# A change to a kernel

A Trainium2 kernel in raw Bass. Each change is traced through the code before it is run; then its result is given, and at the end why.

## The inputs

From the reference program:

~~~python
kernel_name = 'mk_adaln_ffn_d1_seqx_r4_ea4fd5'
_drawn_inputs = setup_inputs
def setup_inputs(seed: int=0):
    np.random.seed(seed)
    _w = jnp.asarray
    def _rec_inputs():
        import jax
        import jax.numpy as jnp
        _rk = jax.random.key(seed)
        x = -0.000125 + 0.9999 * jax.random.normal(jax.random.fold_in(_rk, 1), (32, 64, 1024), jnp.float32)
        _lenS = 64 - jax.random.randint(jax.random.fold_in(_rk, 7), (32,), 0, max(1, 64 // 4) + 1, jnp.int32)
        _lenS2 = 64 - jax.random.randint(jax.random.fold_in(_rk, 8), (32,), 0, max(1, 64 // 4) + 1, jnp.int32)
        itok_B_0_7 = jax.random.randint(jax.random.fold_in(_rk, 11), (32,), 0, 8, jnp.int32)
        return (x, itok_B_0_7)
    x, itok_B_0_7 = _rec_inputs()
    def _L0_cond_setup():
        import jax, jax.numpy as jnp
        import numpy as np
        TOP_K = 2
        LANG_BIAS = 5.0
        SCALING = 32.0 / 16.0
        LANGUAGE_PAD_ID = -1
        key = jax.random.key(seed)
        ks = jax.random.split(key, 6)
        B, T, D, O, E, R = (4, 512, 1024, 1024, 8, 16)
        x = jax.random.normal(ks[0], (B, T, D), dtype=jnp.float32)
        language_ids = jax.random.randint(ks[1], (B,), 0, E).astype(jnp.int64)
        W = jax.random.normal(ks[2], (O, D), dtype=jnp.float32) * (1.0 / np.sqrt(D))
        Wr = jax.random.normal(ks[3], (E, D), dtype=jnp.float32) * (1.0 / np.sqrt(D))
        A = jax.random.normal(ks[4], (E, R, D), dtype=jnp.float32) * (1.0 / np.sqrt(D))
        Bm = jax.random.normal(ks[5], (O, R), dtype=jnp.float32) * 0.0
        Bm = jnp.broadcast_to(Bm, (E, O, R)) + jax.random.normal(ks[5], (E, O, R), dtype=jnp.float32) * 0.02
        return {'x': x, 'language_ids': language_ids, 'W': W, 'Wr': Wr, 'A': A, 'B': Bm}
    _L0_cond_all = _L0_cond_setup()
    _L0_cond_in = {k: v for k, v in _L0_cond_all.items() if k in ('W', 'Wr', 'A', 'B')}
    del _L0_cond_all
    def _L0_ffn_setup():
        import jax, jax.numpy as jnp
        import numpy as np
        OUT, IN, RANK = (1024, 1024, 256)
        B, T = (4, 1024)
        key = jax.random.key(seed)
        kx, ku, ks, kv = jax.random.split(key, 4)
        x = jax.random.normal(kx, (B, T, IN), dtype=jnp.float32)
        U = jax.random.normal(ku, (OUT, RANK), dtype=jnp.float32) / np.sqrt(OUT)
        S = jax.random.uniform(ks, (RANK,), dtype=jnp.float32, minval=0.1, maxval=10.0)
        S = jnp.sort(S)[::-1]
        V = jax.random.normal(kv, (IN, RANK), dtype=jnp.float32) / np.sqrt(IN)
        return {'x': x, 'U': U, 'S': S, 'V': V}
    _L0_ffn_all = _L0_ffn_setup()
    _L0_ffn_in = {k: v for k, v in _L0_ffn_all.items() if k in ('U', 'S', 'V')}
    del _L0_ffn_all
    return {'x': x, 'itok_B_0_7': itok_B_0_7, 'L0_cond_W': _L0_cond_in['W'], 'L0_cond_Wr': _L0_cond_in['Wr'], 'L0_cond_A': _L0_cond_in['A'], 'L0_cond_B': _L0_cond_in['B'], 'L0_ffn_U': _L0_ffn_in['U'], 'L0_ffn_S': _L0_ffn_in['S'], 'L0_ffn_V': _L0_ffn_in['V']}
def setup_inputs(seed=0):
    import zlib
    import numpy as np
    out = dict(_drawn_inputs(seed))
    spreads = {}
    factors = {'L0_cond_Wr': 4.052}
    for name, (base, spread) in spreads.items():
        noise = np.random.default_rng([zlib.crc32(name.encode()), seed]).standard_normal(out[name].shape)
        drawn = base * np.exp(spread * noise) if base else spread * noise
        out[name] = jnp.asarray(drawn.astype(out[name].dtype))
    for name, factor in factors.items():
        out[name] = (out[name] * factor).astype(out[name].dtype)
    return out
~~~

## The kernel

This version passes the check below. Parts that the changes do not touch are left out, as marked.

~~~python
from contextlib import ExitStack
import concourse.bass as bass
from concourse import mybir
F32 = mybir.dt.float32
F32R = mybir.dt.float32r
I32 = mybir.dt.int32
U32 = mybir.dt.uint32
ALU = mybir.AluOpType
ACT = mybir.ActivationFunctionType
LANG_BIAS = 5.0
SCALING = 32.0 / 16.0
def adaln_ffn(nc, xt, x, ids, VW, W, AW, B, U, S, out):
    P = 128
    TILES, _, DC, _ = xt.shape
    D = DC * P
    E = 8
    ER = AW.shape[2] - E
    R = ER // E
    OC, _, HQ = W.shape
    O = OC * P
    RANK = U.shape[1] * P
    MC = RANK // P
    BANK = 512
    HALF = D // BANK
    CPB = BANK // P
# ... lines 26 to 31 stand in the diff
    XR = 6
    GATE_STEPS = 7
    FINS = 4
    assert ER == P and O == D and DC == 2 * MH and RANK * 2 == BANK and COLS <= BANK
    x_v = x.rearrange("(g p) d -> g p d", p=P)
    out_v = out.rearrange("b t d -> (b t) d").rearrange("(g p) d -> g p d", p=P)
    with ExitStack() as ctx:
        def sb(name, shape, dt):
            return ctx.enter_context(nc.sbuf_tensor(name, shape, dt))
        def bank(name):
            return ctx.enter_context(nc.psum_tensor(name, [P, BANK], F32))
        def sem(name):
# ... lines 44 to 51 stand in the diff
        w_lo = sb("w_lo", [P, WRING, HQ], F32R)
# ... lines 53 to 64 stand in the diff
        bv_hi = sb("bv_hi", [P, RANK], F32R)
        bv_lo = sb("bv_lo", [P, RANK], F32R)
        ident = sb("ident", [P, P], F32)
# ... lines 68 to 76 left out
        etop = sb("etop", [P, 2], F32)
        esum = sb("esum", [P, 1], F32)
        rsum = sb("rsum", [P, 1], F32)
# ... lines 80 to 92 stand in the diff
            "p (j n) -> p j n", n=BANK)
        th = v_hi[:, :, :].rearrange("p c n -> p (c n)").rearrange("p (j n) -> p j n", n=BANK)
        tl = v_lo[:, :, :].rearrange("p c n -> p (c n)").rearrange("p (j n) -> p j n", n=BANK)
        pj = [bank("pj0"), bank("pj1")]
# ... lines 97 to 103 stand in the diff
        aw_load = sem("aw_load")
        b_load = sem("b_load")
        u_load = sem("u_load")
        s_load = sem("s_load")
        ids_load = sem("ids_load")
        xt_load = [sem(f"xt_load{j}") for j in range(XTR)]
        x_load = [sem(f"x_load{j}") for j in range(XR)]
        stored = [sem(f"stored{j}") for j in range(XR)]
# ... lines 112 to 116 left out
        w_lo_done = sem("w_lo_done")
# ... lines 118 to 121 left out
        aw_lo = sem("aw_lo")
        b_hi_done = sem("b_hi_done")
        b_lo_done = sem("b_lo_done")
        p_ready = sem("p_ready")
        p_hi = sem("p_hi")
        p_lo = sem("p_lo")
        us_hi_done = sem("us_hi_done")
        us_lo_done = sem("us_lo_done")
        bv_done = sem("bv_done")
        bv_hi_done = sem("bv_hi_done")
        bv_lo_done = sem("bv_lo_done")
# ... lines 133 to 138 stand in the diff
        gh_done = sem("gh_done")
# ... lines 140 to 146 stand in the diff
        sums_done = sem("sums_done")
        za_hi = sem("za_hi")
        za_lo = sem("za_lo")
        zb_hi = sem("zb_hi")
        zb_lo = sem("zb_lo")
# ... lines 152 to 157 left out
        fin_read = sem("fin_read")
# ... lines 159 to 161 left out
        LAST = TILES - 1
        PAIRS = TILES // 2
# ... lines 164 to 166 left out
        READS = 6
        ADDS = 3
        bank_a, bank_b, bank_c, bank_d = fin
# ... lines 170 to 173 left out
        def _(sp):
            def load_w(k):
                sp.dma_start(w_raw[:, k, :], W[k, :, :]).then_inc(w_load[k], 16)
            def load_xt(t):
                if t >= XTR:
                    sp.wait_ge(xt_lo, t - XTR + 1)
                sp.dma_start(xt_raw[:, t % XTR, :, :], xt[t, :, :, :]).then_inc(xt_load[t % XTR], 16)
            def load_x(t):
                if t >= XR:
                    sp.wait_ge(stored[t % XR], 16 * (t // XR))
                sp.dma_start(x_all[:, t % XR, :], x_v[t, :, :]).then_inc(x_load[t % XR], 16)
            def store_head(t):
                sp.wait_ge(end_read, HALF * t + HALF)
                sp.dma_start(out_v[t, :, :], x_all[:, t % XR, :]).then_inc(stored[t % XR], 16)
            def store_pair(p):
                sp.wait_ge(fin_read, READS * (p - 1) + 6)
                sp.dma_start(out_v[2 * p, :, :], x_all[:, (2 * p) % XR, :]).then_inc(stored[(2 * p) % XR], 16)
                sp.wait_ge(side_add, ADDS * (p - 1) + 3)
                sp.dma_start(out_v[2 * p + 1, :, :], x_all[:, (2 * p + 1) % XR, :]).then_inc(stored[(2 * p + 1) % XR], 16)
            first = RANK + P
            sp.dma_start(vw_raw[:, 0, 0:first], VW[0, :, 0:first]).then_inc(vw_load[0], 16)
            load_w(0)
            load_w(1)
            for k in range(2, OC):
                sp.dma_start(vw_raw[:, k, :], VW[k, :, :]).then_inc(vw_load[k], 16)
                load_w(k)
                if k == 2:
                    sp.dma_start(ids_i[:, :], ids).then_inc(ids_load, 16)
                if k == 4:
                    sp.dma_start(aw_raw[:, :, :], AW).then_inc(aw_load, 16)
# ... lines 204 to 227 stand in the diff
            sp.wait_ge(fin_read, READS * (p - 1) + 5)
            sp.wait_ge(side_add, ADDS * (p - 1) + 3)
            sp.dma_start(out_v[2 * p + 1, :, :], x_all[:, (2 * p + 1) % XR, :]).then_inc(stored[(2 * p + 1) % XR], 16)
            sp.wait_ge(fin_read, READS * (p - 1) + 6)
            sp.dma_start(out_v[2 * p, :, BANK:D], x_all[:, (2 * p) % XR, BANK:D]).then_inc(stored[(2 * p) % XR], 16)
            for n in range(5):
                t, lo, hi = ((LAST - 1, 0, BANK), (LAST - 1, BANK, D), (LAST, 0, BANK),
                             (LAST, BANK, BANK + BANK // 2), (LAST, BANK + BANK // 2, D))[n]
                sp.wait_ge(end_read, HEAD_PRODS + n + 1)
                sp.dma_start(out_v[t, :, lo:hi], x_all[:, t % XR, lo:hi]).then_inc(stored[t % XR], 16)
            for j in range(XR):
                n = len(range(j, TILES, XR)) + (2 if j == LAST % XR else 1 if j in ((LAST - 1) % XR, (LAST - 3) % XR) else 0)
                sp.wait_ge(stored[j], 16 * n)
        @block.gpsimd
        def _(pool):
            nc.gpsimd.memset(zeros[:, :].bitcast(F32), 0.0).then_inc(const, 1)
            nc.gpsimd.memset(ident[:, :], 0.0).then_inc(const, 1)
            pool.wait_ge(const, 2)
            nc.gpsimd.affine_select(out=ident[:, :], in_=ident[:, :], compare_op=ALU.not_equal, fill=1.0,
                                    base=0, pattern=[[-1, P]], channel_multiplier=1).then_inc(const, 1)
            for e in range(E):
# ... lines 249 to 256 stand in the diff
                if j == 3:
                    pool.wait_ge(tsum_done, 2)
                a, b = ((y[:, 0, BANK:], y[:, 0, 0:BANK]), (y[:, 1, BANK:], tsum[:, 0, :]),
                        (y[:, 1, BANK:], y[:, 0, BANK:]), (y[:, 1, 0:BANK], tsum[:, 1, :]))[j]
                nc.gpsimd.tensor_sub(tsum[:, j, :], a, b).then_inc(tsum_done, 1)
            def side(t, n, j):
                cols = slice(n * BANK, (n + 1) * BANK)
                pool.wait_ge(x_load[t % XR], 16 * (t // XR + 1))
                nc.gpsimd.tensor_add(x_all[:, t % XR, cols], x_all[:, t % XR, cols], ups[:, j, :]).then_inc(side_add, 1)
# ... lines 266 to 290 stand in the diff
                nc.tensor.matmul(dst, l_hi, r_hi, start=first, stop=False, skip_group_check=shared)
                nc.tensor.matmul(dst, l_hi, r_lo, start=False, stop=False, skip_group_check=shared)
                return nc.tensor.matmul(dst, l_lo, r_hi, start=False, stop=last, skip_group_check=shared)
# ... lines 294 to 296 left out
            def p_first():
                last = None
                pe.wait_ge(v_hi_done, 1)
                for m in range(MH):
# ... lines 301 to 304 left out
                    cols = slice(m * P, (m + 1) * P)
                    nc.tensor.matmul(p_dst(0, m), w_hi[:, 0, cols], v_hi[:, 0, :], start=False, stop=False,
                                     skip_group_check=True)
                pe.wait_ge(v_lo_done, 1)
                for m in range(MH):
                    cols = slice(m * P, (m + 1) * P)
                    nc.tensor.matmul(p_dst(0, m), w_hi[:, 0, cols], v_lo[:, 0, :], start=False, stop=False,
                                     skip_group_check=True)
                pe.wait_ge(w_lo_done, 1)
                for m in range(MH):
                    cols = slice(m * P, (m + 1) * P)
                    last = nc.tensor.matmul(p_dst(0, m), w_lo[:, 0, cols], v_hi[:, 0, :], start=False, stop=True,
                                            skip_group_check=True)
                last.then_inc(w_used, 1)
            def p_chunk(i):
                k, h = divmod(i, 2)
                pe.wait_ge(w_lo_done, i + 1)
                if h == 0:
                    pe.wait_ge(v_lo_done, k + 1)
                for m in range(MH):
                    cols = slice(m * P, (m + 1) * P)
                    last = triple(p_dst(h, m), w_hi[:, i % WRING, cols], w_lo[:, i % WRING, cols],
                                  v_hi[:, k, :], v_lo[:, k, :], False, True, shared=True)
                    if k == OC - 1 and m % 2 == 1:
# ... lines 329 to 357 stand in the diff
                triple(dst[:, :], zh[:, q, x, :], zl[:, q, x, :], y_hi, y_lo, first, last, shared=True).then_inc(prod, 1)
            def us(m, n):
                cols = slice(n * BANK, (n + 1) * BANK)
                return us_hi[:, m, cols], us_lo[:, m, cols]
# ... lines 362 to 368 left out
            def p1(p):
                pe.wait_ge(za_lo, p + 1)
                free_bank(p, 1, 4)
                product(p, bank_a, 0, *us(0, 0), True, False)
            def p6(p):
                pe.wait_ge(zb_lo, p + 1)
                free_bank(p, 2, 1)
                product(p, bank_b, 4, *t_of(1), True, True)
            def p7(p):
                free_bank(p, 3, 5)
                product(p, bank_c, 5, *t_of(2), True, False)
            def p5(p):
                free_bank(p, 4, 6)
                product(p, bank_d, 3, *t_of(0), True, False)
            def p2(p):
                pe.wait_ge(u_copied, p)
                product(p, bank_a, 1, *us(1, 0), False, True)
            def p4(p):
                pe.wait_ge(fin_read, READS * (p - 1) + 2)
                product(p, bank_c, 2, *t_of(3), False, True)
            def p3(p):
                pe.wait_ge(fin_read, READS * (p - 1) + 3)
                product(p, bank_d, 6, *us(1, 1), False, True)
            def first_part(p):
                if p == 1:
                    pe.wait_ge(tl_done, 2)
                p1(p)
                p6(p)
                p7(p)
                p5(p)
                p2(p)
# ... lines 400 to 409 stand in the diff
            def make_bv():
                pe.wait_ge(b_lo_done, 1)
                for c in range(OC):
# ... lines 413 to 455 stand in the diff
                nc.tensor.matmul(fin[n % FINS][:, :].rearrange("p (c n) -> p c n", c=CPB), zeros[:, :],
                                 zero_row, start=True, stop=True)
            p_first()
# ... lines 459 to 481 stand in the diff
            pe.wait_ge(fin_read, READS * (p - 1) + 4)
            expand(q, bank_a, 0, BANK, D)
            pe.wait_ge(zb_lo, PAIRS)
            pe.wait_ge(fin_read, READS * (p - 1) + 5)
            expand(q, bank_c, MC, 0, BANK)
            pe.wait_ge(fin_read, READS * (p - 1) + 6)
# ... lines 488 to 491 left out
        def _(act):
            def split_w(i):
# ... lines 494 to 502 left out
                nc.scalar.copy(w_hi[:, i % WRING, :], w_chunk(i)).then_inc(w_hi_done, 1)
            def split_v(k):
                act.wait_ge(vw_load[k], 16)
                nc.scalar.copy(v_hi[:, k, :], vw_raw[:, k, 0:RANK]).then_inc(v_hi_done, 1)
            def split_p(b):
                act.wait_ge(p_ready, b + 1)
                nc.scalar.copy(proj_hi[:, 2 * b:2 * b + 2, Z0:COLS],
# ... lines 510 to 518 stand in the diff
                nc.scalar.activation(y[:, m, :], u_raw[:, m, :], ACT.Copy, scale=s_col[:, m:m + 1]).then_inc(y_done, 1)
            def split_t(b):
                act.wait_ge(tsum_done, 2 * b + 2)
                nc.scalar.copy(th[:, 2 * b:2 * b + 2, :], tsum[:, 2 * b:2 * b + 2, :]).then_inc(th_done, 1)
            def zh_free(p):
                if p == 2:
                    act.wait_ge(end_prod, HEAD_PRODS)
# ... lines 526 to 543 stand in the diff
            def copy_u(p):
                act.wait_ge(prod, PRODS * (p - 1) + 1)
# ... lines 546 to 585 stand in the diff
            act.wait_ge(const, 3 + E)
            nc.scalar.activation(esum[:, :], iota_e[:, 0:1], ACT.Exp).then_inc(act_warm, 1)
            act.wait_ge(act_warm, 1)
            for i in range(2 * OC):
# ... lines 590 to 592 left out
                if i == OC:
                    act.wait_ge(aw_load, 16)
                    nc.scalar.copy(proj_hi[:, :, 0:Z0], aw_raw[:, :, :]).then_inc(aw_hi, 1)
                if i == OC + 2:
# ... lines 597 to 622 stand in the diff
            def split_w(i):
                if i == 0:
                    dve.wait_ge(w_first_hi, 1)
                dve.wait_ge(w_hi_done, i + 1)
                nc.vector.tensor_sub(w_lo[:, i % WRING, :], w_chunk(i),
                                     w_hi[:, i % WRING, :].bitcast(F32)).then_inc(w_lo_done, 1)
            def split_v(k):
                dve.wait_ge(v_hi_done, k + 1)
                nc.vector.tensor_sub(v_lo[:, k, :], vw_raw[:, k, 0:RANK], v_hi[:, k, :].bitcast(F32)).then_inc(v_lo_done, 1)
# ... lines 632 to 636 left out
            def split_us(m):
                dve.wait_ge(us_hi_done, m + 1)
                nc.vector.tensor_sub(us_lo[:, m, :], y[:, m, :], us_hi[:, m, :].bitcast(F32)).then_inc(us_lo_done, 1)
# ... lines 640 to 649 left out
            def gates_top(s):
# ... lines 651 to 661 left out
                nc.vector.tensor_tensor(chosen[:, :, :],
                                        iota_e[:, :].rearrange("p (o e) -> p o e", o=1).to_broadcast([P, 2, E]),
                                        top_i[:, 0:2].rearrange("p (j o) -> p j o", o=1).to_broadcast([P, 2, E]),
                                        ALU.is_equal).then_inc(gate_step, 1)
            def gates_apply(s):
                q = s % 2
                n = GATE_STEPS * s
                dve.wait_ge(exp_done, s + 1)
                nc.vector.reciprocal(rsum[:, :], esum[:, :]).then_inc(gate_step, 1)
                dve.wait_ge(gate_step, n + 4)
                nc.vector.tensor_tensor(pick[:, :, :], chosen[:, :, :],
                                        etop[:, :].rearrange("p (j o) -> p j o", o=1).to_broadcast([P, 2, E]),
                                        ALU.mult).then_inc(gate_step, 1)
# ... lines 675 to 708 stand in the diff
                                     zh[:, p % 2, 2:7, :].bitcast(F32)).then_inc(zb_lo, 1)
            def up(p, j):
                if j == 1:
                    dve.wait_ge(u_copied, p)
                dve.wait_ge(prod, PRODS * (p - 1) + j + 1)
                if p >= 2:
                    dve.wait_ge(side_add, ADDS * (p - 2) + 1 + j)
                if j == 2:
                    dve.wait_ge(fin_read, READS * (p - 1) + 1)
                nc.vector.tensor_add(ups[:, j, :], (bank_b if j == 1 else bank_c)[:, :], ups[:, j - 1, :]).then_inc(fin_read, 1)
            def residual(p, src, after, t, n):
                cols = slice(n * BANK, (n + 1) * BANK)
# ... lines 721 to 723 left out
            def xb1(p):
                residual(p, bank_d, 4, 2 * p + 1, 1)
            def xa0(p):
                residual(p, bank_a, 5, 2 * p, 0)
            def xb0(p):
                dve.wait_ge(side_add, ADDS * (p - 1) + 1)
                residual(p, bank_c, 6, 2 * p + 1, 0)
            def xa1(p):
                dve.wait_ge(side_add, ADDS * (p - 1) + 2)
                residual(p, bank_d, 7, 2 * p, 1)
            def residual_end(n, src, t, lo, hi):
# ... lines 735 to 776 stand in the diff
                if i % 2 == 0:
                    split_v(i // 2)
                split_w(i)
                if i == OC - 2:
                    make_target()
                if i == OC:
# ... lines 783 to 812 stand in the diff
            residual_end(HEAD_PRODS, bank_b, LAST - 1, 0, BANK)
            residual_end(HEAD_PRODS + 1, bank_a, LAST - 1, BANK, D)
            residual_end(HEAD_PRODS + 2, bank_c, LAST, 0, BANK)
            residual_end(HEAD_PRODS + 3, bank_d, LAST, BANK, BANK + BANK // 2)
            residual_end(HEAD_PRODS + 4, bank_b, LAST, BANK + BANK // 2, D)
def kernel(**inputs):
# ... lines 819 to 821 left out
    P = 128
    x = np.ascontiguousarray(inputs["x"])
    NB, SEQ, D = x.shape
    TILES, DC = NB * SEQ // P, D // P
    A, Wr, B, U, S, V = (np.asarray(inputs[n]) for n in
                         ("L0_cond_A", "L0_cond_Wr", "L0_cond_B", "L0_ffn_U", "L0_ffn_S", "L0_ffn_V"))
    E, R, _ = A.shape
    O, RANK = V.shape
    OC = O // P
    W = np.asarray(inputs["L0_cond_W"]).reshape(P, OC, D)
# ... lines 832 to 853 left out
~~~

## The check

Each version is built for the chip and then run in the instruction-level simulator with its race detector on. The run must end, and the outputs must be finite and agree with the reference within bounds. A version can fail by a data race, a semaphore race, a deadlock, NaN or inf, wrong values, a read of memory that it has not written, or a refusal by the build. The simulator fills memory that was never written with NaN and refuses most reads of bytes that still belong to an earlier tile.

## Change 1, to the kernel above

~~~diff
--- before.py
+++ after.py
@@ -26,6 +26,7 @@
     LOG = ER
     Z0 = ER + E
     COLS = ER + E + RANK
+    TCOLS = ER + E + P
     MH = HQ // P
     WRING = 4
     XTR = 4
@@ -44,8 +45,8 @@
             return ctx.enter_context(nc.semaphore(name))
         x_all = sb("x_all", [P, XR, D], F32)
         xt_raw = sb("xt_raw", [P, XTR, DC, P], F32)
-        xT_hi = sb("xT_hi", [P, 2, DC, P], F32R)
-        xT_lo = sb("xT_lo", [P, 2, DC, P], F32R)
+        xT_hi = sb("xT_hi", [P, XTR, DC, P], F32R)
+        xT_lo = sb("xT_lo", [P, XTR, DC, P], F32R)
         vw_raw = sb("vw_raw", [P, OC, RANK + HQ], F32)
         w_raw = sb("w_raw", [P, OC, HQ], F32)
         w_hi = sb("w_hi", [P, WRING, HQ], F32R)
@@ -53,12 +54,10 @@
         v_hi = sb("v_hi", [P, OC, RANK], F32R)
         v_lo = sb("v_lo", [P, OC, RANK], F32R)
         aw_raw = sb("aw_raw", [P, DC, ER + E], F32)
-        b_raw = sb("b_raw", [P, OC, ER], F32)
         b_hi = sb("b_hi", [P, OC, ER], F32R)
         b_lo = sb("b_lo", [P, OC, ER], F32R)
         proj_hi = sb("proj_hi", [P, DC, COLS], F32R)
         proj_lo = sb("proj_lo", [P, DC, COLS], F32R)
-        u_raw = sb("u_raw", [P, MC, O], F32)
         us_hi = sb("us_hi", [P, MC, O], F32R)
         us_lo = sb("us_lo", [P, MC, O], F32R)
         s_col = sb("s_col", [P, MC], F32)
@@ -80,13 +79,16 @@
         chosen = sb("chosen", [P, 2, E], F32)
         pick = sb("pick", [P, 2, E], F32)
         gate = sb("gate", [P, E], F32)
-        gh = sb("gh", [P, ER], F32)
-        ghT_hi = sb("ghT_hi", [P, P], F32R)
-        ghT_lo = sb("ghT_lo", [P, P], F32R)
-        z_sb = sb("z_sb", [P, RANK], F32)
+        gh = sb("gh", [P, 2, ER], F32)
+        ghT_hi = sb("ghT_hi", [P, 2 * P], F32R)
+        ghT_lo = sb("ghT_lo", [P, 2 * P], F32R)
+        z_sb = sb("z_sb", [P, 2, P], F32)
         zs = sb("zs", [P, 5, P], F32)
         zh = w_hi[:, :, :].rearrange("p c n -> p (c n)")[:, 0:2 * 7 * P].rearrange("p (q j n) -> p q j n", q=2, j=7)
         zl = w_lo[:, :, :].rearrange("p c n -> p (c n)")[:, 0:2 * 7 * P].rearrange("p (q j n) -> p q j n", q=2, j=7)
+        w_flat = w_raw[:, :, :].rearrange("p c n -> p (c n)")
+        b_raw = w_flat[:, 0:OC * ER].rearrange("p (c n) -> p c n", c=OC)
+        u_raw = w_flat[:, OC * ER:OC * ER + MC * O].rearrange("p (m o) -> p m o", m=MC)
         y = vw_raw[:, :, :].rearrange("p c n -> p (c n)")[:, 0:MC * O].rearrange("p (m o) -> p m o", m=MC)
         tsum = vw_raw[:, :, :].rearrange("p c n -> p (c n)")[:, MC * O:2 * MC * O].rearrange("p (j n) -> p j n", n=BANK)
         ups = vw_raw[:, :, :].rearrange("p c n -> p (c n)")[:, 2 * MC * O:2 * MC * O + 3 * BANK].rearrange(
@@ -97,7 +99,9 @@
         fin = [bank(f"fin{n}") for n in range(FINS)]
         gt = bank("gt")
         zt = bank("zt")
-        bv_ps = zt[:, RANK:2 * RANK]
+        gt_both = gt[:, 0:2 * P]
+        bv_ps = gt[:, RANK:2 * RANK]
+        zt_v = zt[:, :].rearrange("p (m t n) -> p m t n", m=MC, t=2)
         vw_load = [sem(f"vw_load{k}") for k in range(OC)]
         vw_rest_load = sem("vw_rest_load")
         w_load = [sem(f"w_load{k}") for k in range(OC)]
@@ -133,6 +137,7 @@
         xt_hi = sem("xt_hi")
         xt_lo = sem("xt_lo")
         pj_done = sem("pj_done")
+        xt_used = sem("xt_used")
         gate_step = sem("gate_step")
         dtop_ready = sem("dtop_ready")
         exp_done = sem("exp_done")
@@ -140,7 +145,6 @@
         gt_done = sem("gt_done")
         gt_hi = sem("gt_hi")
         gt_lo = sem("gt_lo")
-        z_done = sem("z_done")
         z_copied = sem("z_copied")
         zt_done = sem("zt_done")
         x22_copied = sem("x22_copied")
@@ -204,24 +208,27 @@
                 if k == 5:
                     load_xt(0)
                 if k == 6:
-                    sp.dma_start(b_raw[:, :, :], B).then_inc(b_load, 16)
-            load_xt(1)
+                    sp.wait_ge(w_lo_done, 4)
+                    sp.dma_start(b_raw, B).then_inc(b_load, 16)
+            for t in range(1, XTR):
+                load_xt(t)
             sp.dma_start(s_col[:, :], S).then_inc(s_load, 16)
-            sp.dma_start(u_raw[:, :, :], U).then_inc(u_load, 16)
-            for t in range(2, XTR):
-                load_xt(t)
+            sp.wait_ge(w_lo_done, 12)
+            sp.dma_start(u_raw, U).then_inc(u_load, 16)
             for t in range(XR):
                 load_x(t)
-            for s in range(TILES):
-                if s + XTR < TILES:
-                    load_xt(s + XTR)
-                if s >= 6 and s % 2 == 0:
-                    load_x(s)
-                    load_x(s + 1)
-                if s in (4, 5):
-                    store_head(s - 4)
-                if s >= 7 and s % 2 == 1:
-                    store_pair((s - 5) // 2)
+            for p in range(PAIRS):
+                if 2 * p >= XR:
+                    load_x(2 * p)
+                    load_x(2 * p + 1)
+                if 2 * p + XTR < TILES:
+                    load_xt(2 * p + XTR)
+                    load_xt(2 * p + 1 + XTR)
+                if p == 2:
+                    store_head(0)
+                    store_head(1)
+                if p >= 3:
+                    store_pair(p - 2)
             p = PAIRS - 2
             sp.wait_ge(fin_read, READS * (p - 1) + 4)
             sp.dma_start(out_v[2 * p, :, 0:BANK], x_all[:, (2 * p) % XR, 0:BANK]).then_inc(stored[(2 * p) % XR], 16)
@@ -249,8 +256,8 @@
                 nc.gpsimd.memset(iota_e[:, e:e + 1], float(e)).then_inc(const, 1)
             def split_x(t):
                 pool.wait_ge(xt_hi, t + 1)
-                nc.gpsimd.tensor_sub(xT_lo[:, t % 2, :, :], xt_raw[:, t % XTR, :, :],
-                                     xT_hi[:, t % 2, :, :].bitcast(F32)).then_inc(xt_lo, 1)
+                nc.gpsimd.tensor_sub(xT_lo[:, t % XTR, :, :], xt_raw[:, t % XTR, :, :],
+                                     xT_hi[:, t % XTR, :, :].bitcast(F32)).then_inc(xt_lo, 1)
             def make_tsum(j):
                 if j == 1:
                     pool.wait_ge(tsum_done, 1)
@@ -266,25 +273,22 @@
             split_x(0)
             split_x(1)
             split_x(2)
+            pool.wait_ge(gh_done, 2)
+            split_x(3)
             pool.wait_ge(y_done, 2)
-            make_tsum(0)
-            make_tsum(1)
-            split_x(3)
-            pool.wait_ge(gh_done, 3)
-            make_tsum(2)
-            make_tsum(3)
-            for t in range(4, 7):
-                split_x(t)
-            for p in range(1, PAIRS - 1):
-                pool.wait_ge(fin_read, READS * (p - 1) + 1)
-                side(2 * p + 1, 0, 1)
-                side(2 * p, 1, 1)
-                if 2 * p + 5 < TILES:
-                    split_x(2 * p + 5)
-                pool.wait_ge(fin_read, READS * (p - 1) + 3)
-                side(2 * p + 1, 1, 2)
-                if 2 * p + 6 < TILES:
-                    split_x(2 * p + 6)
+            for j in range(4):
+                make_tsum(j)
+            for p in range(1, PAIRS):
+                if p < PAIRS - 1:
+                    pool.wait_ge(gh_done, 2 * p + 2)
+                    split_x(2 * p + 2)
+                    split_x(2 * p + 3)
+                if p >= 2:
+                    pool.wait_ge(fin_read, READS * (p - 2) + 1)
+                    side(2 * p - 1, 0, 1)
+                    side(2 * p - 2, 1, 1)
+                    pool.wait_ge(fin_read, READS * (p - 2) + 3)
+                    side(2 * p - 1, 1, 2)
         @block.tensor
         def _(pe):
             def triple(dst, l_hi, l_lo, r_hi, r_lo, first, last, shared=False):
@@ -329,29 +333,54 @@
                         last.then_inc(p_ready, 1)
                 if k < OC - 1:
                     last.then_inc(w_used, 1)
-            def project(t, k):
-                q = t % 2
-                return triple(pj[q][:, 0:COLS], xT_hi[:, q, k, :], xT_lo[:, q, k, :],
-                              proj_hi[:, k, :], proj_lo[:, k, :], k == 0, k == DC - 1)
-            def transpose_gh(t):
-                pe.wait_ge(gh_done, t + 1)
-                nc.tensor.transpose(gt[:, 0:P], gh[:, :], ident[:, :]).then_inc(gt_done, 1)
-            def mix(t):
-                pe.wait_ge(gt_lo, t + 1)
-                triple(pj[t % 2][:, Z0:COLS], ghT_hi[:, :], ghT_lo[:, :], bv_hi[:, :], bv_lo[:, :],
-                       False, True, shared=True).then_inc(z_done, 1)
-            def transpose_z(t):
-                p = t // 2
-                pe.wait_ge(z_copied, t + 1)
-                if p >= 1 and t % 2 == 0:
+            def project(t):
+                q, r = t % 2, t % XTR
+                pe.wait_ge(xt_lo, t + 1)
+                if t >= 2:
+                    pe.wait_ge(gh_done, t - 1)
+                    pe.wait_ge(z_copied, t - 1)
+                for k in range(DC):
+                    if t == 0 and k == 0:
+                        pe.wait_ge(aw_lo, 1)
+                    if t == 0 and k % 2 == 0:
+                        pe.wait_ge(p_lo, k // 2 + 1)
+                    last = triple(pj[q][:, 0:TCOLS], xT_hi[:, r, k, :], xT_lo[:, r, k, :],
+                                  proj_hi[:, k, 0:TCOLS], proj_lo[:, k, 0:TCOLS], k == 0, k == DC - 1)
+                    if t == 2 and k == MH:
+                        mix(0)
+                last.then_inc(pj_done, 1)
+            def half_t(p):
+                r = (2 * p) % XTR
+                dst = zt_v[:, 1, :, :]
+                for k in range(DC):
+                    last = triple(dst, proj_hi[:, k, TCOLS:COLS], proj_lo[:, k, TCOLS:COLS],
+                                  xT_hi[:, r:r + 2, k, :], xT_lo[:, r:r + 2, k, :], k == 0, False, shared=True)
+                last.then_inc(xt_used, 1)
+            def zt_free(p):
+                if p >= 1:
                     pe.wait_ge(za_lo, p)
-                if p == 1 and t % 2 == 1:
+                if p == 1:
                     pe.wait_ge(zb_lo, 1)
                 if p >= 2:
                     pe.wait_ge(sums_done, 4 * (p - 1))
-                c = RANK * (t % 2)
+            def transposes(p):
+                pe.wait_ge(z_copied, 2 * p + 2)
+                for t in range(2):
+                    nc.tensor.transpose(zt_v[:, 0, t, :], z_sb[:, t, :], ident[:, :])
+                pe.wait_ge(gh_done, 2 * p + 2)
+                if p >= 1:
+                    pe.wait_ge(gt_lo, p)
+                for t in range(2):
+                    last = nc.tensor.transpose(gt[:, t * P:(t + 1) * P], gh[:, t, :], ident[:, :])
+                last.then_inc(gt_done, 1)
+            def mix(p):
+                if p == 0:
+                    pe.wait_ge(bv_lo_done, 1)
+                pe.wait_ge(gt_lo, p + 1)
                 for m in range(MC):
-                    last = nc.tensor.transpose(zt[:, c + m * P:c + (m + 1) * P], z_sb[:, m * P:(m + 1) * P], ident[:, :])
+                    cols = slice(m * P, (m + 1) * P)
+                    last = triple(zt[:, 2 * m * P:2 * (m + 1) * P], bv_hi[:, cols], bv_lo[:, cols],
+                                  ghT_hi[:, :], ghT_lo[:, :], False, True, shared=True)
                 last.then_inc(zt_done, 1)
             def product(p, dst, x, y_hi, y_lo, first, last):
                 q = p % 2
@@ -400,10 +429,8 @@
             def second_part(p):
                 p4(p)
                 p3(p)
-            def expand(q, dst, x, lo, hi, us_wait=False):
+            def expand(q, dst, x, lo, hi):
                 for m in range(MC):
-                    if us_wait:
-                        pe.wait_ge(us_lo_done, m + 1)
                     last = triple(dst[:, 0:hi - lo], zh[:, q, x + m, :], zl[:, q, x + m, :],
                                   us_hi[:, m, lo:hi], us_lo[:, m, lo:hi], m == 0, m == MC - 1)
                 last.then_inc(end_prod, 1)
@@ -413,43 +440,6 @@
                     last = triple(bv_ps, b_hi[:, c, :], b_lo[:, c, :], v_hi[:, c, :], v_lo[:, c, :],
                                   c == 0, c == OC - 1)
                 last.then_inc(bv_done, 1)
-            def step(s, gh_at=1, mix_at=4, z_later=False):
-                pe.wait_ge(xt_lo, s + 1)
-                if s >= 2:
-                    pe.wait_ge(z_copied, s - 1)
-                for k in range(DC):
-                    if s == 0 and k == 0:
-                        pe.wait_ge(aw_lo, 1)
-                    if s == 0 and k % 2 == 0:
-                        pe.wait_ge(p_lo, k // 2 + 1)
-                    last = project(s, k)
-                    if s >= 1 and k == gh_at:
-                        transpose_gh(s - 1)
-                    if s >= 1 and k == mix_at and k < DC - 1:
-                        if s == 1:
-                            pe.wait_ge(bv_lo_done, 1)
-                        mix(s - 1)
-                last.then_inc(pj_done, 1)
-                if s == 0:
-                    make_bv()
-                if s >= 1 and mix_at == DC - 1:
-                    mix(s - 1)
-                if s >= 1 and not z_later:
-                    transpose_z(s - 1)
-                if s == 2:
-                    pe.wait_ge(za_lo, 1)
-                    expand(0, bank_a, 0, 0, BANK, us_wait=True)
-                    transpose_z(1)
-                    expand(0, bank_b, 0, BANK, D)
-                if s == 3:
-                    pe.wait_ge(zb_lo, 1)
-                    expand(0, bank_c, MC, 0, BANK)
-                if s == 4:
-                    expand(0, bank_d, MC, BANK, D)
-                if s >= 5 and s % 2 == 1 and s < LAST:
-                    first_part((s - 3) // 2)
-                if s >= 6 and s % 2 == 0:
-                    second_part((s - 4) // 2)
             pe.wait_ge(const, 1)
             zero_row = zeros[:, :].rearrange("p (o n) -> p o n", o=1).to_broadcast([P, CPB, P])
             for n in range(7):
@@ -459,23 +449,33 @@
             for i in range(1, 2 * OC):
                 p_chunk(i)
             pe.wait_ge(const, 3)
-            step(0)
-            step(1, mix_at=5)
-            step(2, gh_at=5, mix_at=DC - 1, z_later=True)
-            for s in range(3, TILES):
-                step(s)
+            project(0)
+            make_bv()
+            project(1)
+            half_t(0)
+            transposes(0)
+            for p in range(1, PAIRS):
+                project(2 * p)
+                if p >= 3:
+                    second_part(p - 2)
+                project(2 * p + 1)
+                if p == 1:
+                    pe.wait_ge(us_lo_done, MC)
+                    pe.wait_ge(za_lo, 1)
+                    expand(0, bank_a, 0, 0, BANK)
+                    expand(0, bank_b, 0, BANK, D)
+                    pe.wait_ge(zb_lo, 1)
+                    expand(0, bank_c, MC, 0, BANK)
+                    expand(0, bank_d, MC, BANK, D)
+                else:
+                    first_part(p - 1)
+                zt_free(p)
+                transposes(p)
+                half_t(p)
+                mix(p)
             p = PAIRS - 2
             q = (PAIRS - 1) % 2
-            p1(p)
-            p6(p)
-            p7(p)
-            p5(p)
-            transpose_gh(LAST)
-            p2(p)
-            p4(p)
-            mix(LAST)
-            p3(p)
-            transpose_z(LAST)
+            second_part(p)
             pe.wait_ge(za_lo, PAIRS)
             pe.wait_ge(fin_read, READS * (p - 1) + 1)
             expand(q, bank_b, 0, 0, BANK)
@@ -510,9 +510,9 @@
                                fin[b][:, :].rearrange("p (c n) -> p c n", c=2)).then_inc(p_hi, 1)
             def split_x(t):
                 act.wait_ge(xt_load[t % XTR], 16 * (t // XTR + 1))
-                if t >= 2:
-                    act.wait_ge(pj_done, t - 1)
-                nc.scalar.copy(xT_hi[:, t % 2, :, :], xt_raw[:, t % XTR, :, :]).then_inc(xt_hi, 1)
+                if t >= XTR:
+                    act.wait_ge(xt_used, (t - XTR) // 2 + 1)
+                nc.scalar.copy(xT_hi[:, t % XTR, :, :], xt_raw[:, t % XTR, :, :]).then_inc(xt_hi, 1)
             def split_us(m):
                 nc.scalar.copy(us_hi[:, m, :], y[:, m, :]).then_inc(us_hi_done, 1)
             def make_y(m):
@@ -526,18 +526,15 @@
                 if p >= 3:
                     act.wait_ge(prod, PRODS * (p - 2))
             def split_za(p):
-                act.wait_ge(zt_done, 2 * p + 1)
+                act.wait_ge(zt_done, p + 1)
                 zh_free(p)
-                nc.scalar.copy(zh[:, p % 2, 0:MC, :], zt[:, 0:RANK].rearrange("p (m n) -> p m n", m=MC)).then_inc(za_hi, 1)
+                nc.scalar.copy(zh[:, p % 2, 0:MC, :], zt_v[:, :, 0, :]).then_inc(za_hi, 1)
             def split_zb_plain(p):
-                act.wait_ge(zt_done, 2 * p + 2)
-                nc.scalar.copy(zh[:, p % 2, MC:2 * MC, :],
-                               zt[:, RANK:2 * RANK].rearrange("p (m n) -> p m n", m=MC)).then_inc(zb_hi, 1)
+                nc.scalar.copy(zh[:, p % 2, MC:2 * MC, :], zt_v[:, :, 1, :]).then_inc(zb_hi, 1)
             def copy_x22(p):
-                act.wait_ge(zt_done, 2 * p + 2)
                 if p >= 2:
                     act.wait_ge(zb_lo, p)
-                nc.scalar.copy(zs[:, 0, :], zt[:, RANK + P:2 * RANK]).then_inc(x22_copied, 1)
+                nc.scalar.copy(zs[:, 0, :], zt_v[:, 1, 1, :]).then_inc(x22_copied, 1)
             def split_zb(p):
                 act.wait_ge(sums_done, 4 * (p - 1) + 4)
                 nc.scalar.copy(zh[:, p % 2, 2:7, :], zs[:, :, :]).then_inc(zb_hi, 1)
@@ -546,40 +543,37 @@
                 if p >= 2:
                     act.wait_ge(fin_read, READS * (p - 2) + 1)
                 nc.scalar.copy(ups[:, 0, :], bank_a[:, :]).then_inc(u_copied, 1)
-            def split_gh(t):
-                act.wait_ge(gt_done, t + 1)
-                nc.scalar.copy(ghT_hi[:, :], gt[:, 0:P]).then_inc(gt_hi, 1)
+            def split_gh(p):
+                act.wait_ge(gt_done, p + 1)
+                nc.scalar.copy(ghT_hi[:, :], gt_both).then_inc(gt_hi, 1)
             def copy_z(t):
-                act.wait_ge(z_done, t + 1)
-                nc.scalar.copy(z_sb[:, :], pj[t % 2][:, Z0:COLS]).then_inc(z_copied, 1)
+                act.wait_ge(pj_done, t + 1)
+                nc.scalar.copy(z_sb[:, t % 2, :], pj[t % 2][:, Z0:TCOLS]).then_inc(z_copied, 1)
             def exp_top(s):
                 act.wait_ge(dtop_ready, s + 1)
                 nc.scalar.activation(etop[:, :], dtop[:, :], ACT.Exp, accum_out=esum[:, :]).then_inc(exp_done, 1)
-            def step(s):
-                copy_z(s - 1)
-                if s % 2 == 1:
-                    split_za((s - 1) // 2)
-                    exp_top(s)
-                    if s >= 5:
-                        copy_u((s - 3) // 2)
-                    if s + 2 < TILES:
-                        split_x(s + 2)
-                    if s < LAST:
-                        split_gh(s)
-                elif s == 2:
-                    exp_top(s)
+            def pair(p):
+                split_za(p - 1)
+                if p == 1:
                     split_zb_plain(0)
-                    split_x(4)
-                    split_gh(s)
+                else:
+                    copy_x22(p - 1)
+                    split_zb(p - 1)
+                copy_z(2 * p)
+                exp_top(2 * p)
+                if p < PAIRS - 1:
+                    split_x(2 * p + 2)
+                if p == 1:
                     split_t(0)
+                copy_z(2 * p + 1)
+                exp_top(2 * p + 1)
+                if p >= 2:
+                    copy_u(p - 1)
+                if p < PAIRS - 1:
+                    split_x(2 * p + 3)
+                if p == 1:
                     split_t(1)
-                else:
-                    exp_top(s)
-                    copy_x22((s - 2) // 2)
-                    split_gh(s)
-                    split_zb((s - 2) // 2)
-                    if s + 2 < TILES:
-                        split_x(s + 2)
+                split_gh(p)
             first = RANK + P
             act.dma_start(vw_raw[:, 0, first:], VW[0, :, first:]).then_inc(vw_rest_load, 16)
             act.dma_start(vw_raw[:, 1, :], VW[1, :, :]).then_inc(vw_load[1], 16)
@@ -597,26 +591,30 @@
                     split_x(0)
                 if i == OC + 4:
                     act.wait_ge(b_load, 16)
-                    nc.scalar.copy(b_hi[:, :, :], b_raw[:, :, :]).then_inc(b_hi_done, 1)
+                    nc.scalar.copy(b_hi[:, :, :], b_raw).then_inc(b_hi_done, 1)
+                if i == OC + 6:
+                    split_x(1)
             for b in range(FINS):
                 split_p(b)
-            split_x(1)
+            copy_z(0)
             exp_top(0)
             split_x(2)
+            act.wait_ge(bv_done, 1)
+            nc.scalar.activation(bv_hi[:, :], bv_ps, ACT.Copy, scale=SCALING).then_inc(bv_hi_done, 1)
             act.wait_ge(s_load, 16)
             act.wait_ge(u_load, 16)
-            for m in range(MC):
-                make_y(m)
+            make_y(0)
+            copy_z(1)
+            exp_top(1)
+            make_y(1)
+            split_x(3)
             act.wait_ge(y_done, 2)
-            act.wait_ge(bv_done, 1)
-            nc.scalar.activation(bv_hi[:, :], bv_ps, ACT.Copy, scale=SCALING).then_inc(bv_hi_done, 1)
             split_gh(0)
             split_us(0)
             split_us(1)
-            for s in range(1, TILES):
-                step(s)
-            split_gh(LAST)
-            copy_z(LAST)
+            for p in range(1, PAIRS):
+                pair(p)
+            split_za(PAIRS - 1)
             split_zb_plain(PAIRS - 1)
         @block.vector
         def _(dve):
@@ -675,34 +673,34 @@
                 dve.wait_ge(gate_step, n + 6)
                 nc.vector.tensor_add(gate[:, :], pick[:, 0, :], pick[:, 1, :]).then_inc(gate_step, 1)
                 dve.wait_ge(gate_step, n + 7)
-                nc.vector.scalar_tensor_tensor(gh[:, :].rearrange("p (e r) -> p e r", e=E),
+                nc.vector.scalar_tensor_tensor(gh[:, q, :].rearrange("p (e r) -> p e r", e=E),
                                                pj[q][:, 0:ER].rearrange("p (e r) -> p e r", e=E), rsum[:, :],
                                                gate[:, :].rearrange("p (e o) -> p e o", o=1).to_broadcast([P, E, R]),
                                                ALU.mult, ALU.mult).then_inc(gh_done, 1)
-            def split_gh(t):
-                dve.wait_ge(gt_hi, t + 1)
-                nc.vector.tensor_sub(ghT_lo[:, :], gt[:, 0:P], ghT_hi[:, :].bitcast(F32)).then_inc(gt_lo, 1)
+            def split_gh(p):
+                dve.wait_ge(gt_hi, p + 1)
+                nc.vector.tensor_sub(ghT_lo[:, :], gt_both, ghT_hi[:, :].bitcast(F32)).then_inc(gt_lo, 1)
             def split_t(b):
                 dve.wait_ge(th_done, b + 1)
                 nc.vector.tensor_sub(tl[:, 2 * b:2 * b + 2, :], tsum[:, 2 * b:2 * b + 2, :],
                                      th[:, 2 * b:2 * b + 2, :].bitcast(F32)).then_inc(tl_done, 1)
             def split_za(p):
                 dve.wait_ge(za_hi, p + 1)
-                nc.vector.tensor_sub(zl[:, p % 2, 0:MC, :], zt[:, 0:RANK].rearrange("p (m n) -> p m n", m=MC),
+                nc.vector.tensor_sub(zl[:, p % 2, 0:MC, :], zt_v[:, :, 0, :],
                                      zh[:, p % 2, 0:MC, :].bitcast(F32)).then_inc(za_lo, 1)
             def split_zb_plain(p):
                 dve.wait_ge(zb_hi, p + 1)
-                nc.vector.tensor_sub(zl[:, p % 2, MC:2 * MC, :], zt[:, RANK:2 * RANK].rearrange("p (m n) -> p m n", m=MC),
+                nc.vector.tensor_sub(zl[:, p % 2, MC:2 * MC, :], zt_v[:, :, 1, :],
                                      zh[:, p % 2, MC:2 * MC, :].bitcast(F32)).then_inc(zb_lo, 1)
             def sums(p):
                 n = 4 * (p - 1)
                 dve.wait_ge(x22_copied, p)
-                nc.vector.tensor_add(zs[:, 1, :], zt[:, RANK:RANK + P], zs[:, 0, :]).then_inc(sums_done, 1)
+                nc.vector.tensor_add(zs[:, 1, :], zt_v[:, 0, 1, :], zs[:, 0, :]).then_inc(sums_done, 1)
                 dve.wait_ge(sums_done, n + 1)
-                nc.vector.tensor_sub(zs[:, 2, :], zs[:, 1, :], zt[:, 0:P]).then_inc(sums_done, 1)
+                nc.vector.tensor_sub(zs[:, 2, :], zs[:, 1, :], zt_v[:, 0, 0, :]).then_inc(sums_done, 1)
                 dve.wait_ge(sums_done, n + 2)
                 nc.vector.tensor_sub(zs[:, 3, :], zs[:, 0, :], zs[:, 2, :]).then_inc(sums_done, 1)
-                nc.vector.tensor_sub(zs[:, 4, :], zt[:, P:RANK], zs[:, 2, :]).then_inc(sums_done, 1)
+                nc.vector.tensor_sub(zs[:, 4, :], zt_v[:, 1, 0, :], zs[:, 2, :]).then_inc(sums_done, 1)
             def split_zb(p):
                 dve.wait_ge(zb_hi, p + 1)
                 nc.vector.tensor_sub(zl[:, p % 2, 2:7, :], zs[:, :, :],
@@ -735,42 +733,36 @@
                 dve.wait_ge(x_load[t % XR], 16 * (t // XR + 1))
                 dve.wait_ge(end_prod, n + 1)
                 nc.vector.tensor_add(x_all[:, t % XR, lo:hi], src[:, 0:hi - lo], x_all[:, t % XR, lo:hi]).then_inc(end_read, 1)
-            def step(s):
-                p = (s - 3) // 2
-                if s >= 5 and s % 2 == 1:
-                    split_zb(p)
-                gates_top(s)
-                gates_apply(s)
-                if s == 2:
+            def pair(p):
+                split_za(p - 1)
+                if p == 1:
+                    split_zb_plain(0)
+                    split_us(0)
+                    split_us(1)
+                else:
+                    sums(p - 1)
+                    split_zb(p - 1)
+                if p >= 3:
+                    xb0(p - 2)
+                    xa1(p - 2)
+                gates_top(2 * p)
+                gates_apply(2 * p)
+                gates_top(2 * p + 1)
+                gates_apply(2 * p + 1)
+                if p == 1:
                     residual_end(0, bank_a, 0, 0, BANK)
-                    split_zb_plain(0)
                     residual_end(1, bank_b, 0, BANK, D)
-                    split_gh(s)
                     split_t(0)
-                elif s == 3:
                     residual_end(2, bank_c, 1, 0, BANK)
-                    split_za(1)
-                    split_gh(s)
+                    residual_end(3, bank_d, 1, BANK, D)
+                    split_gh(p)
                     split_t(1)
-                elif s == 4:
-                    sums(1)
-                    split_gh(s)
-                    residual_end(3, bank_d, 1, BANK, D)
-                elif s == LAST:
-                    up(p, 1)
-                    up(p, 2)
-                elif s % 2 == 1:
-                    up(p, 1)
-                    up(p, 2)
-                    xb1(p)
-                    xa0(p)
-                    split_za(p + 1)
-                    split_gh(s)
                 else:
-                    sums((s - 2) // 2)
-                    split_gh(s)
-                    xb0(p)
-                    xa1(p)
+                    up(p - 1, 1)
+                    up(p - 1, 2)
+                    xb1(p - 1)
+                    xa0(p - 1)
+                    split_gh(p)
             dve.wait_ge(vw_load[0], 16)
             nc.vector.tensor_copy(w_hi[:, 0, 0:P], w_chunk(0)[:, 0:P]).then_inc(w_first_hi, 1)
             for i in range(2 * OC):
@@ -783,30 +775,23 @@
                     dve.wait_ge(aw_hi, 1)
                     nc.vector.tensor_sub(proj_lo[:, :, 0:Z0], aw_raw[:, :, :],
                                          proj_hi[:, :, 0:Z0].bitcast(F32)).then_inc(aw_lo, 1)
+            dve.wait_ge(b_hi_done, 1)
+            nc.vector.tensor_sub(b_lo[:, :, :], b_raw, b_hi[:, :, :].bitcast(F32)).then_inc(b_lo_done, 1)
             for b in range(FINS):
                 split_p(b)
-            dve.wait_ge(b_hi_done, 1)
-            nc.vector.tensor_sub(b_lo[:, :, :], b_raw[:, :, :], b_hi[:, :, :].bitcast(F32)).then_inc(b_lo_done, 1)
             dve.wait_ge(setup, 2)
             gates_top(0)
             gates_apply(0)
             dve.wait_ge(bv_hi_done, 1)
             nc.vector.scalar_tensor_tensor(bv_lo[:, :], bv_ps, SCALING, bv_hi[:, :].bitcast(F32),
                                            ALU.mult, ALU.subtract).then_inc(bv_lo_done, 1)
-            split_gh(0)
-            split_us(0)
             gates_top(1)
             gates_apply(1)
-            split_za(0)
-            split_gh(1)
-            split_us(1)
-            for s in range(2, TILES):
-                step(s)
+            split_gh(0)
+            for p in range(1, PAIRS):
+                pair(p)
             p = PAIRS - 2
-            split_gh(LAST)
             split_za(PAIRS - 1)
-            xb1(p)
-            xa0(p)
             xb0(p)
             split_zb_plain(PAIRS - 1)
             xa1(p)
~~~

### Trace

**Step 1. Inventory.**
- Constants and buffers: `TCOLS = ER + E + P` = 264, against `COLS` = 392. `xT_hi/xT_lo` grow from 2 to `XTR` = 4 slots. `b_raw` and `u_raw` become views of `w_raw`. `gh`, `ghT_*` and `z_sb` hold two tiles.
- PSUM: `bv_ps` moves from `zt` to `gt[:,256:512]`. `zt_v` views `zt` as (m, t, n): m=0 is columns 0-255, m=1 is 256-511.
- Semaphores: `xt_used` is added, `z_done` is removed.
- SP: the B and U loads wait on `w_lo_done`; the main loop goes by pairs.
- Pool: `split_x` uses four slots, paced by `gh_done`; sides are reordered.
- PE: `project`, `half_t`, `zt_free`, `transposes` and `mix` replace the old step; `mix` now accumulates into `zt`.
- ACT and DVE: `zt` views, `copy_z` on `pj_done`, loops by pairs.

**Step 2. Do B and U overwrite live W?** `HQ` = MH·P = 512. B takes 8·128 = 1024 floats, which is `w_raw` rows 0 and 1. U takes floats 1024-3071, rows 2-5. `sp.wait_ge(w_lo_done, 4)` and `12` cover chunks 0-3 and 0-11. If chunk i takes row i//2 (the `w_chunk` definition is left out), these are exactly the rows needed. W rows 6 and 7 lie beyond. ACT reads `b_raw` after `b_load` and `u_raw` after `u_load`; DVE reads `b_raw` after `b_hi_done`. All bytes have a writer before the first read.

**Step 3. xT slots.** `split_x(4)` writes slot 0 after `act.wait_ge(xt_used, 1)`, which `half_t(0)` raises after `project(0)` and `project(1)` on the same PE queue. `split_x(5)` needs the same value, since `half_t(0)` reads slots 0 and 1. `split_x(30)` needs (26)//2+1 = 14, raised by `half_t(13)`, which reads slots 2 and 3. Pool's low part follows `xt_hi`. The raw slot is reloaded after `xt_lo`. Closed.

**Step 4. Deadlock over the first pairs.** PE: `project(0)`, `make_bv`, `project(1)`, `half_t(0)`, `transposes(0)` with `z_copied` 2 and `gh_done` 2. ACT reaches `copy_z(1)` after `bv_done`, U and `make_y(0)`; U needs only `w_lo_done` 12. DVE reaches `gh_done` 2 after `bv_lo`. In `project(2)`, `mix(0)` waits for `gt_lo` 1; ACT's `split_gh(0)` needs `split_x(3)` and `y_done`, both free. `zt_done` 1 then opens ACT's `split_za(0)`. The expands need `us_lo_done` 2, `za_lo` 1 and `zb_lo` 1, all early in DVE `pair(1)`. `mix(1)` needs `gt_lo` 2, behind four `residual_end` calls whose products PE issued earlier. No cycle.

**Step 5. A middle trip and the end.** At p=3 PE runs `second_part(1)`, needing `fin_read` 2 and 3; DVE's `up(1,·)`, `xb1(1)` and `xa0(1)` in pair 2 provide 4. Pool does pair 1's sides at its p=2. SP at p=3 waits `fin_read` 6, from `xb0(1)` and `xa1(1)` in DVE pair 3. ACT `split_za(3)` in pair 4 waits `prod` 7, reached by `second_part(1)`. For `split_za(15)`, `prod` 91 comes with `second_part(13)` at PE p=15. Nothing hangs on printed lines.

**Step 6. Reuse of single buffers.** `copy_z(2)` overwrites `z_sb[:,0]` after ACT saw `zt_done` 1, later on PE than `transposes(0)`. `gates_apply(2)` rewrites `gh[:,0]` after DVE's `split_gh(0)`, which followed `gt_done` 1. `split_gh(1)` rewrites `ghT_hi` after `zt_done` 1. `project(2)` rewrites `pj[0]` after `gh_done` 1 and `z_copied` 1. The first gt transpose follows `gh_done` 2, raised on DVE after `bv_lo` read the same bank. These are ordered.

**Step 7. Bank sharing between engines.** After `split_za(p)` raises `za_hi`, ACT goes on to `copy_x22(p)` on `zt` while DVE's `split_za(p)` reads `zt`. Likewise `copy_z(t)` now waits only for `pj_done`, beside DVE's reading of `pj`. The Trainium skill's PSUM page states that two engines on one bank and quadrant collide, reads against reads included. So a bank-conflict fault is possible if the simulator judges simultaneous reads; as data these are reads only, with no changed bytes. The first lines of `gates_top` are left out, so its starting wait cannot be read. This stays open as a possible B.

**Step 8. Operand shapes of `half_t` and `mix`.** `half_t` has stationary `proj_hi[:, k, 264:392]`, 128 columns, and moving `xT_hi[:, r:r+2, k, :]`, 2×128, into `zt_v[:,1]`, 2×128 within one bank. `mix` moves 256 columns of `ghT` into 256 columns of `zt`. The contraction is 128 in both. Legal. The intended sum is z transposed plus BV times gate: for m=0 onto the transposes of `z_sb`, for m=1 onto `half_t`'s sums.

**Step 9. Do the written-bits survive until `mix`?** `mix` issues with `first=False`, so each first matmul adds only where the bit is set and overwrites where clear. The PSUM page says a start matmul clears the bits of the whole 2 KiB bank in the quadrants it writes, leaving the data.

For p ≥ 1 the order is:

`transposes(p)`
`half_t(p)`
`mix(p)`

`half_t` has `k == 0` as its start flag and writes columns 256-511 over 128 partitions. Its first matmul therefore clears the bits of columns 0-255 too, after the transposes put z there. Nothing sets them again before `mix`. In `mix(p)` with m=0, the `l_hi·r_hi` matmul finds clear bits in columns 0-255 and overwrites; the two following matmuls add. What remains is only the low-rank term, and the first half of z is lost for both tiles. `skip_group_check=shared` silences a check but changes no bits.

**Step 10. Is p = 0 different?** There `half_t(0)` precedes `transposes(0)`. The transposes print no start argument. If they start their own groups, as an ordinary single transpose does, the second clears columns 0-127 and the whole m=1 half; `mix(0)` then overwrites most of it. If they do not clear, p=0 survives, but step 9 does not depend on their flag. `zeros` matmuls restore nothing, since they run only at setup.

**Step 11. Do wrong numbers matter, and are they finite?** `split_za(p)` takes `zt_v[:, :, 0, :]` and the B side takes t=1, so missing m=0 terms enter every product of pairs 1-15. The base projection x·(V·W) is not small beside the gated low-rank term, whose B has scale 0.02. The error is large. Every overwritten element has a finite product, so no NaN arises, and every semaphore still fires.

**Step 12. Weighing.** The certain fault, on every schedule, is the start flag of `half_t(p)` clearing the bits of the transposes sharing `zt`, so that `mix(p)` replaces half of z. The possible fault is the simultaneous ACT and DVE reads of one bank in step 7. No cycle and no unwritten read was found. The forecast is that the run ends with finite but wrong outputs.

Verdict before the run: it gives wrong values (chance of passing: 23 in 100).

### Result

The version failed with a data race.

~~~text
PsumBankConflict: PSUM bank conflict (core 0): Activation READ(pj0) and the earlier DVE READ(pj0) both use PSUM bank 0, partitions 0-31, and nothing orders them: the earlier instruction is DVE instruction #34 and engine Activation is only synchronized with DVE instructions through #33.
Prior Instruction I-1881 : DVE TensorScalarPtr wait:S[pj_done]>=1 out=[dt.float32@logit_set:[[8, 128], [1, 8]]] in=[dt.float32@target_set:[[128, 128], [1, 8]], 5, dt.float32@pj0_set+128:[[512, 128], [1, 8]]] op0=AluOpType.mult reverse0=False op1=AluOpType.add reverse1=False apply_transpose=False is_tensor_scalar_addr=False is_scalar_tensor_tensor=True is_tensor_tensor_scan=False negate_second_output=False  update:S[gate_step]++1
Current Instruction I-1613 : ACT TensorCopy wait:S[pj_done]>=1 out=[dt.float32@z_sb_set:[[256, 128], [1, 128]]] in=[dt.float32@pj0_set+136:[[512, 128], [1, 128]]]  update:S[z_copied]++1
~~~

## Trying a fix

Step 7 found it: `copy_z(0)` reads `pj0` from column 136 on `pj_done` 1, like the `logit_set` instruction, DVE #34. `gates_top` must wait for `z_copied`. The same slip on `zt` needs `za_lo` before `copy_x22` and `split_zb_plain`.

~~~diff
--- before.py
+++ after.py
@@ -531,6 +531,8 @@
                 nc.scalar.copy(zh[:, p % 2, 0:MC, :], zt_v[:, :, 0, :]).then_inc(za_hi, 1)
             def split_zb_plain(p):
+                act.wait_ge(za_lo, p + 1)
                 nc.scalar.copy(zh[:, p % 2, MC:2 * MC, :], zt_v[:, :, 1, :]).then_inc(zb_hi, 1)
             def copy_x22(p):
+                act.wait_ge(za_lo, p + 1)
                 if p >= 2:
                     act.wait_ge(zb_lo, p)
@@ -647,4 +649,5 @@
                     ALU.is_equal).then_inc(setup, 1)
             def gates_top(s):
+                dve.wait_ge(z_copied, s + 1)
                 q = s % 2
                 n = GATE_STEPS * s
~~~

Each pair of readers of `pj` and `zt` now has an order. No cycle follows: ACT runs `copy_z(t)` before `exp_top(t)`, and DVE runs `split_za(p)` before anything that needs `x22_copied` or the plain `zb_hi`. The weight lies on a second fault: by step 9, the start flag of `half_t(p)` clears the bits of the transposes before `mix(p)`. Wrong values are therefore the likeliest result. Chance of passing: 12 in 100.

The patched version gave wrong values.

~~~text
output 0 (32, 64, 1024): relative error 8.623e-01 (under 2e-2 is asked for); farthest at (7, 15, 474): -0.29688596725463867 for 14.999473571777344
~~~

### A second try, on top of the first

The run shows the first fault gone: no conflict is reported, and wrong values, which it hid, now show. The farthest element, at (7, 15, 474), is row 7·64+15 = 463, tile 3, in pair 1. There `transposes(1)` fills columns 0-255 of `zt`; then `half_t(1)` starts with `k == 0`, and that clears the written-bits of the whole bank. The m=0 matmuls of `mix(1)` overwrite z instead of adding, as step 9 found. The change's shared use of `zt` set this off. Swapping the calls is not enough: if a transpose starts its own group, it clears its neighbours' bits, also at p=0. The repair leaves one start, in `half_t`, puts it first, and forms z transposed by non-starting matmuls against `ident`, which overwrite clear bits and set them.

~~~diff
--- before.py
+++ after.py
@@ -367,5 +367,6 @@
                 pe.wait_ge(z_copied, 2 * p + 2)
                 for t in range(2):
-                    nc.tensor.transpose(zt_v[:, 0, t, :], z_sb[:, t, :], ident[:, :])
+                    nc.tensor.matmul(zt_v[:, 0, t, :], z_sb[:, t, :], ident[:, :], start=False, stop=False,
+                                     skip_group_check=True)
                 pe.wait_ge(gh_done, 2 * p + 2)
                 if p >= 1:
@@ -471,6 +472,6 @@
                     first_part(p - 1)
                 zt_free(p)
+                half_t(p)
                 transposes(p)
-                half_t(p)
                 mix(p)
             p = PAIRS - 2
~~~

Each pair now has one clearing matmul in `zt`, before z and the gated term arrive, so `mix(p)` adds to both halves. `zt_free(p)` still precedes every write, and `half_t` only raises `xt_used` earlier. The transposes into `gt` need no accumulation. The remaining risks are an F32 matmul among F32R ones in one bank, its precision, and a fault in left-out lines; all look small. Chance of passing: 84 in 100.

The patched version passed the check.

The check passes, so both faults are gone in it; the patched version was not run on a chip. The added waits and the reordered `zt` writes were tested together in this run, so neither `zt` wait is proven alone. Nor was the swap of `half_t` and `transposes` run without the matmul form for z, so no run shows that both were needed. The patch gives up DVE's gate reads starting beside `copy_z`, ACT's second `zt` copy beside `split_za`, and the transpose form for z.

## Why change 1 failed

By the Trainium skill's PSUM page, two engines that use one bank and quadrant at the same time collide on a chip, reads included: `PSUM_COLLISION` and wrong data. Before the change, `z_done` followed `gt_lo` and so `gh_done`; for `zt`, `exp_top` waited on DVE in the loop. A start clears a bank's bits in its quadrants, so no start in that bank and quadrant may come between the write of a value and the matmul that adds to it. The old `mix` added into `pj` after `project`'s only start.

The trace in hindsight. Step 7 had the mechanism and both places, then left it as "a possible B", conditional on whether "the simulator judges simultaneous reads". A race detector asks for an ordering, not for overlap. The hidden start of `gates_top` was not needed: a wait there on `z_copied` would not fit the passing kernel, where a tile's `z_copied` came after its `gh_done`. The `split_za` and `copy_x22` pair on `zt` was fully printed and unordered after `za_hi`.

Step 12 therefore ranked wrongly for this run: the unordered reads occur at tile 0, long before outputs are compared. Its wrong values were real too, and appeared once the reads were ordered.

Steps 3, 5 and 11 counted too many tiles. `TILES = NB * SEQ // P` is 32·64/128 = 16, so `PAIRS` is 8, and there is no `split_x(30)`, `half_t(13)` or `split_za(15)`. The last cases are `split_x(14)` and `split_x(15)`, which need `xt_used` 6 from `half_t(5)`, and `split_za(7)`, which needs `prod` 35 from `second_part(5)` at PE p=7. The orderings argued in steps 3 and 5 hold with these numbers.

Step 11's range is pairs 1-7, and "every product" is too wide: in pairs 1-6, x=1 and x=2 take only m=1 values. Step 10's question about p=0 was not settled by a run; the patched version does not depend on the answer.

To carry over. When a change replaces a late semaphore by an earlier one before a PSUM read, list every other engine's access to that bank in the same quadrants and find the wait, or chain of waits, that orders each pair, reads against reads included. When it adds a group to a bank, check that no start in the same quadrants falls between a value's write and the matmul that adds to it.
